# A change to a kernel

A Trainium2 kernel in raw Bass. Each change is traced through the code before it is run; then its result is given, and at the end why.

## The inputs

From the reference program:

~~~python
kernel_name = 'mk_adj_ffn_d2_adj_r2_04e87b'
~~~

The reference program's inputs, by name, type and shape:

~~~text
x: float32 [8, 1024, 128]
adj: int32 [8, 1024, 1024]
L0_gnn_W: float32 [128, 128]
L0_gnn_a: float32 [256, 1]
L0_ffn_gamma: float32 [128]
L0_ffn_beta: float32 [128]
L0_ffn_Wr: float32 [128, 8]
L0_ffn_br: float32 [8]
L0_ffn_W1: float32 [8, 128, 256]
L0_ffn_b1: float32 [8, 256]
L0_ffn_W2: float32 [8, 256, 128]
L0_ffn_b2: float32 [8, 128]
L1_gnn_W: float32 [128, 128]
L1_gnn_a: float32 [32]
L1_ffn_Wr: float32 [128, 8]
L1_ffn_br: float32 [8]
L1_ffn_ln_g: float32 [8, 128]
L1_ffn_ln_b: float32 [8, 128]
L1_ffn_W1: float32 [8, 128, 512]
L1_ffn_b1: float32 [8, 512]
L1_ffn_W2: float32 [8, 512, 128]
L1_ffn_b2: float32 [8, 128]
~~~

## The kernel

This version passes the check below. Parts that the changes do not touch are left out, as marked.

~~~python
import concourse.bass as bass
from concourse import mybir
from contextlib import ExitStack
P = 128
B, N, D = 8, 1024, 128
NT = N // P
HALF = N // 2
EPS = 1e-5
FP32, FP32R, BF16 = mybir.dt.float32, mybir.dt.float32r, mybir.dt.bfloat16
FP8, I32, U32 = mybir.dt.float8e4, mybir.dt.int32, mybir.dt.uint32
ALU = mybir.AluOpType
ACT = mybir.ActivationFunctionType
AX = mybir.AxisListType
def wait(eng, s, v):
    if not isinstance(v, int) or v > 0:
        eng.wait_ge(s, v)
# ... lines 17 to 35 left out
TB = 512
NB = B * N * 2 // TB + 7
# ... lines 38 to 41 left out
E = 8
NR = 12
EXW = 256 // P + 2 + D
# ... lines 45 to 47 left out
def router(nc, sb, sem, K, L, px, Wr, br, W1, b1, W2, b2, gamma, beta, RB, ex=None, padt=None, G=None):
    last = L == 1
    H = W1.shape[2]
    HB = H // P
    EX = HB + 2 + D
    x_sb, ident, tab = K["x"], K["ident"], K["tab"]
    rows_d, ex_d = K["xs_dram"], K["ex_dram"][L]
    S = lambda n: sem(f"r{L}_{n}")
    T = lambda n, s, d: sb(f"r{L}_{n}", s, d)
# ... lines 57 to 60 left out
    if ex is None:
        ex = T("ex", [P, E, EX], FP32)
        padt = T("padt", [P, 4, RW], FP32)
        G = T("G", [P, 2, NB, E - 1], FP32)
# ... lines 65 to 97 left out
    blk, blki = T("blk", [P, NB], FP32), T("blki", [P, NB], I32)
# ... lines 99 to 101 left out
    tb = T("tb", [P, 3, NB], FP32)
    lgp = px[0][:, 0:NT * E].rearrange("p (t e) -> p t e", e=E)
    pfx = px[1][:, 0:(NT + 1) * E].rearrange("p (t e) -> p t e", e=E)
    s_w, s_ex, s_exd, s_c, s_k, s_kd = S("w"), S("ex"), S("exd"), S("c"), S("k"), S("kd")
    s_wrg, s_bw, s_brp, s_br = S("wrg"), S("bw"), S("brp"), S("br")
    s_st, s_mv, s_v, s_vr, s_pwi, s_rs, s_nb = S("st"), S("mv"), S("v"), S("vr"), S("pwi"), S("rs"), S("nb")
    s_xl, s_dup, s_xp0, s_XTf, s_lg, s_lgr, s_lgu = S("xl"), S("dup"), S("xp0"), S("XTf"), S("lg"), S("lgr"), S("lgu")
    s_r, s_dif, s_e, s_oh, s_pp, s_pf = S("r"), S("dif"), S("e"), S("oh"), S("pp"), S("pf")
    s_meta, s_pos, s_t, s_tab, s_pad = S("meta"), S("pos"), S("t"), S("tab"), S("pad")
    s_sc = [S(f"sc{i}") for i in range(RB)]
    class R:
        pass
    def sp_setup(sp):
        sp.dma_start(wr[:, :], Wr).then_inc(s_w, 16)
        sp.dma_start(brb[:, :], br.rearrange("(o e) -> o e", o=1).to_broadcast([P, E])).then_inc(s_w, 16)
        with nc.allow_non_contiguous_dma(reason="small"):
            if not last:
                sp.dma_start(gam[:, :], gamma.rearrange("(d o) -> d o", o=1)).then_inc(s_w, 16)
                sp.dma_start(bet[:, :], beta.rearrange("(d o) -> d o", o=1)).then_inc(s_w, 16)
            for k in range(HB):
                sp.dma_start(ex[:, :, k:k + 1], b1.rearrange("e (k p) -> p e k", p=P)[:, :, k:k + 1]).then_inc(s_ex, 16)
            for v, col in ((gamma, HB), (beta, HB + 1)):
                if last:
                    sp.dma_start(ex[:, :, col:col + 1], v.rearrange("e (d o) -> d e o", o=1)).then_inc(s_ex, 16)
                else:
                    sp.dma_start(ex[:, :, col:col + 1], v.rearrange("(d e o) -> d e o", e=1, o=1).to_broadcast([P, E, 1])).then_inc(s_ex, 16)
            sp.dma_start(ex[:, :, HB + 2:EX], b2.rearrange("(o e) d -> o e d", o=1).to_broadcast([P, E, D])).then_inc(s_ex, 16)
    def sp_params(sp):
        sp.wait_ge(s_ex, 16 * (HB + 3))
        sp.dma_start(ex_d.rearrange("e p w -> p e w"), ex[:, :, :]).then_inc(s_exd, 16)
    def sp_pads(sp):
# ... lines 133 to 135 left out
        for e in range(E):
            first = sp.value_load(runi[0:1, e:e + 1], min_val=0, max_val=DUMMY)
            sp.dma_start(rows_d[bass.ds(first, TB), :].rearrange("(p r) w -> p r w", r=4), padt[:, :, :]).then_inc(s_pad, 16)
# ... lines 139 to 142 left out
    def pool_setup(pool):
        pool.iota(iotai[:, :], pattern=[[1, 16]], base=0, channel_multiplier=0).then_inc(s_c, 1)
        pool.iota(blki[:, :], pattern=[[1, NB]], base=0, channel_multiplier=0).then_inc(s_c, 1)
# ... lines 146 to 164 left out
    def pool_scatter(pool, c, k):
# ... lines 166 to 169 left out
        for t in range(NT):
            pool.indirect_dma_start(rows_d, bass.IndirectOffsetOnAxis(ap=pos[:, c % 2, k, t:t + 1], axis=0),
                                    row[:, c % RB, k, t, :], None, bounds_check=ROWS - 1, oob_is_err=False).then_inc(s_sc[c % RB], 16)
    def dve_setup(dve):
# ... lines 174 to 182 left out
        if last:
            dve.wait_ge(s_w, 32)
            dve.tensor_copy(wrg[:, :], wr[:, :]).then_inc(s_wrg, 1)
        else:
            dve.wait_ge(s_w, 64)
            dve.tensor_scalar(wrg[:, :], wr[:, :], gam[:, :], None, ALU.mult).then_inc(s_wrg, 1)
            dve.tensor_copy(betw[:, :], bet[:, :].to_broadcast([P, P])).then_inc(s_bw, 1)
        dve.wait_ge(s_k, 8)
    def dve_biases(dve):
        if not last:
# ... lines 193 to 216 left out
    def dve_choose(dve, c):
        r0 = c * NR
        io = iota[:, :].unsqueeze(1).to_broadcast([P, NT, E])
        wide = lambda a: a.unsqueeze(2).to_broadcast([P, NT, E])
        biases = brb[:, :].unsqueeze(1).to_broadcast([P, NT, E])
        dve.wait_ge(s_lgr, c + 1)
        if last:
# ... lines 224 to 247 left out
        dve.tensor_tensor(wgt[:, 0, :], top[:, 1, :], top[:, 0, :], ALU.subtract).then_inc(s_dif, 1)
        wait(dve, s_pp, c)
        dve.tensor_tensor(ohb[:, 0:NT, :], oh[:, 0, :, :], oh[:, 1, :, :], ALU.add).then_inc(s_oh, 1)
    def dve_place(dve, c):
# ... lines 252 to 264 left out
        dve.tensor_tensor(pall[:, :, :], pfs[:, 0:NT, :], run[:, :].unsqueeze(1).to_broadcast([P, NT, E]), ALU.add).then_inc(s_t, 1)
# ... lines 266 to 274 left out
    def dve_table(dve):
# ... lines 276 to 279 left out
        dve.tensor_tensor(cnt[:, :], run[:, :], run0[:, :], ALU.subtract).then_inc(s_t, 1)
        dve.tensor_copy(runi[:, :], run[:, :]).then_inc(s_t, 1)
        dve.wait_ge(s_t, t0 + 2)
        dve.tensor_tensor(over[:, :, :], cnt[:, :].unsqueeze(2).to_broadcast([P, E, 16]), m512[:, :].unsqueeze(1).to_broadcast([P, E, 16]), ALU.is_gt).then_inc(s_t, 1)
# ... lines 284 to 286 left out
        dve.tensor_tensor(cum[:, :, :], tri[:, :, :], nbk[:, :].unsqueeze(1).to_broadcast([P, E, E]), ALU.mult).then_inc(s_t, 1)
# ... lines 288 to 290 left out
        dve.tensor_tensor(G[:, 0, :, :], blk[:, :].unsqueeze(2).to_broadcast([P, NB, E - 1]), cbi[:, 0:E - 1].unsqueeze(1).to_broadcast([P, NB, E - 1]), ALU.is_ge).then_inc(s_t, 1)
        dve.tensor_tensor(tb[:, 2, :], blk[:, :], cbi[:, E - 1:E].to_broadcast([P, NB]), ALU.is_ge).then_inc(s_t, 1)
        dve.wait_ge(s_t, t0 + 8)
        dve.tensor_tensor(G[:, 1, :, :], G[:, 0, :, :], nbk[:, 0:E - 1].unsqueeze(1).to_broadcast([P, NB, E - 1]), ALU.mult).then_inc(s_t, 1)
# ... lines 295 to 297 left out
        dve.tensor_copy(tab[:, 0, :], tb[:, 0, :]).then_inc(s_t, 1)
# ... lines 299 to 307 left out
        dve.tensor_scalar(tab[:, 1, :], tb[:, 0, :], float(DUMMY), None, ALU.min).then_inc(s_tab, 1)
    def pe_setup(pe):
        if not last:
# ... lines 311 to 314 left out
    def pe_transpose(pe, c, g):
# ... lines 316 to 318 left out
        else:
            wait(pe, s_pf, c)
            if c == 0 and not last:
# ... lines 322 to 330 left out
    def pe_prefix(pe, c):
        pe.wait_ge(s_oh, 2 * c + 2)
        pe.matmul(px[1][:, 0:(NT + 1) * E], upper[:, :], ohb[:, :, :], start=True, stop=False)
        for t in range(NT):
            ins = pe.matmul(px[1][:, (t + 1) * E:(NT + 1) * E], ones[:, :], ohb[:, t, :].unsqueeze(1).to_broadcast([P, NT - t, E]), start=False, stop=(t == NT - 1))
        ins.then_inc(s_pp, 1)
    def act_normalise(act, c):
# ... lines 338 to 340 left out
        for t in range(NT):
            ins = act.activation(row[:, q, 0, t, 0:D], x_sb[:, c * NT + t, :], ACT.Identity, scale=pwo[:, v, 0, t:t + 1], bias=nb[:, v, t:t + 1])
            if t % 4 == 3:
                ins.then_inc(s_xl, 1)
    def act_copy(act, c):
        q = c % RB
        act.wait_ge(s_xl, c * 2 + 2)
        act.activation(row[:, q, 1, :, 0:D], row[:, q, 0, :, 0:D], ACT.Copy).then_inc(s_dup, 1)
    def act_evacuate(act, c, g):
        act.wait_ge(s_xp0, c * 2 + g + 1)
        wait(act, s_lg, c)
        act.activation(XTf[:, g * 512:(g + 1) * 512], px[g][:, :], ACT.Copy).then_inc(s_XTf, 1)
    def act_logits(act, c):
        act.wait_ge(s_lg, c + 1)
        wait(act, s_lgu, c)
        act.activation(lgr[:, :, :], lgp[:, :, :], ACT.Copy).then_inc(s_lgr, 1)
    def act_prefix(act, c):
        act.wait_ge(s_pp, c + 1)
        wait(act, s_t, 5 * (c - 1) + 4)
        act.activation(pfs[:, :, :], pfx[:, :, :], ACT.Copy).then_inc(s_pf, 1)
    R.sp_setup, R.sp_params, R.sp_pads = sp_setup, sp_params, sp_pads
    R.pool_setup, R.pool_roots, R.pool_gate, R.pool_scatter = pool_setup, pool_roots, pool_gate, pool_scatter
    R.dve_setup, R.dve_biases, R.dve_statistics, R.dve_shift, R.dve_choose, R.dve_place, R.dve_table = dve_setup, dve_biases, dve_statistics, dve_shift, dve_choose, dve_place, dve_table
    R.pe_setup, R.pe_transpose, R.pe_logits, R.pe_prefix = pe_setup, pe_transpose, pe_logits, pe_prefix
    R.act_normalise, R.act_copy, R.act_evacuate, R.act_logits, R.act_prefix = act_normalise, act_copy, act_evacuate, act_logits, act_prefix
    R.s_k, R.s_br, R.s_lgr, R.s_exd = s_k, s_br, s_lgr, s_exd
    return R
def phase_route(nc, sb, pb, sem, K, L, Wr, br, W1, b1, W2, b2, gamma, beta):
    px = [pb(f"r{L}_px{i}", [P, 512], FP32) for i in range(2)]
    R = router(nc, sb, sem, K, L, px, Wr, br, W1, b1, W2, b2, gamma, beta, 3)
    with nc.Block() as block:
        @block.sync
        def _(sp):
            R.sp_setup(sp)
            R.sp_params(sp)
            R.sp_pads(sp)
        @block.gpsimd
        def _(pool):
            R.pool_setup(pool)
            R.pool_roots(pool, 0)
            for c in range(B):
                if c + 1 < B:
                    R.pool_roots(pool, c + 1)
                if c:
                    R.pool_scatter(pool, c - 1, 0)
                    R.pool_scatter(pool, c - 1, 1)
                R.pool_gate(pool, c)
            R.pool_scatter(pool, B - 1, 0)
            R.pool_scatter(pool, B - 1, 1)
        @block.vector
        def _(dve):
            R.dve_setup(dve)
            R.dve_biases(dve)
            R.dve_statistics(dve, 0)
            R.dve_shift(dve, 0)
            for c in range(B):
                if c + 1 < B:
                    R.dve_statistics(dve, c + 1)
                R.dve_choose(dve, c)
                if c + 1 < B:
                    R.dve_shift(dve, c + 1)
                R.dve_place(dve, c)
            R.dve_table(dve)
        @block.tensor
        def _(pe):
            R.pe_setup(pe)
            for c in range(B):
                R.pe_transpose(pe, c, 0)
                R.pe_transpose(pe, c, 1)
                R.pe_logits(pe, c)
                R.pe_prefix(pe, c)
        @block.scalar
        def _(act):
            act.wait_ge(R.s_k, 2)
            for c in range(B):
                R.act_normalise(act, c)
                R.act_evacuate(act, c, 0)
                R.act_evacuate(act, c, 1)
                R.act_copy(act, c)
                R.act_logits(act, c)
                R.act_prefix(act, c)
def phase_blocks(nc, sb, pb, sem, K, L, Wr, br, W1, b1, W2, b2, gamma, beta):
    H = W1.shape[2]
    HB = H // P
    EX = HB + 2 + D
    NM = NB * HB
    AHEAD, SKEW, GS, XB, WB, YB, TR = 2, 2, 4, 8, 5, 3, 3
    last = L == 1
    x_sb, ident, tab = K["x"], K["ident"], K["tab"]
# ... lines 430 to 438 stand in the diff
    XTh, XTl = T("XTh", [P, TR, TB], FP32R), T("XTl", [P, TR, TB], FP32R)
    g = T("g", [P, GS, TB], FP32)
    yt = T("yt", [P, 2, 4, D], FP32)
    ys = T("ys", [P, YB, 4, D], FP32)
    yb = T("yb", [P, 2, NT, 2, D], FP32)
    hps = [pb(f"f{L}_hps{i}", [P, TB], FP32) for i in range(4)]
    ops = [pb(f"f{L}_ops{i}", [P, 4, D], FP32) for i in range(2)]
    xps = [pb(f"f{L}_xps{i}", [P, TB], FP32) for i in range(2)]
    s_X = [S(f"X{i}") for i in range(XB)]
    s_W = [S(f"W{i}") for i in range(WB)]
    s_xp, s_XT, s_XTl, s_wh, s_wl = S("xp"), S("XT"), S("XTl"), S("wh"), S("wl")
    s_h, s_g, s_y, s_yt, s_ysc = S("h"), S("g"), S("y"), S("yt"), S("ysc")
# ... lines 451 to 471 stand in the diff
            for b in range(B):
                wait(sp, s_add, 2 * (b - 1))
                sp.dma_start(yb[:, b % 2, :, :, :], y_d[b * N:(b + 1) * N, :, :].rearrange("(t p) k d -> p t k d", p=P)).then_inc(s_yl[b % 2], 16)
                if last and b:
                    sp.wait_ge(s_add, 2 * b)
                    sp.dma_start(K["out"][:, (b - 1) * NT:b * NT, :], x_sb[:, (b - 1) * NT:b * NT, :]).then_inc(s_out, 16)
            if last:
                sp.wait_ge(s_add, 2 * B)
                sp.dma_start(K["out"][:, (B - 1) * NT:B * NT, :], x_sb[:, (B - 1) * NT:B * NT, :]).then_inc(s_out, 16)
                sp.wait_ge(s_out, 16 * B)
        @block.gpsimd
        def _(pool):
            for i in range(NB):
                pool.wait_ge(s_ysc, i + 1)
                for r in range(4):
                    pool.indirect_dma_start(y_d.rearrange("n k d -> (n k) d"), bass.IndirectOffsetOnAxis(ap=Xb[:, i % XB, r, D:D + 1].bitcast(U32), axis=0),
                                            ys[:, i % YB, r, :], None, bounds_check=2 * B * N - 1, oob_is_err=False).then_inc(s_ys[i % YB], 16)
        @block.vector
        def _(dve):
            def split_x(i):
                dve.wait_ge(s_XT, 2 * i + 2)
                wait(dve, s_h, (i - TR + 1) * HB)
# ... lines 494 to 503 stand in the diff
                wait(dve, s_ys[i % YB], 64 * (i // YB))
                dve.tensor_tensor(ys[:, i % YB, :, :], yt[:, i % 2, :, :], Xb[:, i % XB, :, D + 1:D + 2].to_broadcast([P, 4, D]), ALU.mult).then_inc(s_ysc, 1)
            for i in range(AHEAD):
# ... lines 507 to 517 stand in the diff
                xb = x_sb[:, b * NT:(b + 1) * NT, :]
                dve.tensor_tensor(xb, xb, yb[:, b % 2, :, 0, :], ALU.add).then_inc(s_add, 1)
                dve.wait_ge(s_add, 2 * b + 1)
                dve.tensor_tensor(xb, xb, yb[:, b % 2, :, 1, :], ALU.add).then_inc(s_add, 1)
        @block.tensor
        def _(pe):
            def transpose_block(i):
                pe.wait_ge(s_X[i % XB], 16 * (i // XB + 1))
                wait(pe, s_XT, 2 * (i - 1))
                for r in range(4):
                    ins = pe.transpose(xps[i % 2][:, r * P:(r + 1) * P], Xb[:, i % XB, r, 0:D], ident[:, :])
                ins.then_inc(s_xp, 1)
            def hidden(m):
                i, k = m // HB, m % HB
                t, sl = i % TR, slice(k * P, (k + 1) * P)
                if k == 0:
                    pe.wait_ge(s_wl, i + 1)
                    pe.wait_ge(s_XTl, i + 1)
                wait(pe, s_g, m - 3)
                pe.matmul(hps[m % 4][:, :], w1h[:, t, sl], XTh[:, t, :], start=True, stop=False)
                pe.matmul(hps[m % 4][:, :], w1h[:, t, sl], XTl[:, t, :], start=False, stop=False)
                pe.matmul(hps[m % 4][:, :], w1l[:, t, sl], XTh[:, t, :], start=False, stop=True).then_inc(s_h, 1)
            def outputs(m):
                i, k = m // HB, m % HB
# ... lines 542 to 549 stand in the diff
            for m in range(NM + SKEW):
                if m < NM:
                    hidden(m)
                    if m % HB == 0 and m // HB + AHEAD < NB:
                        transpose_block(m // HB + AHEAD)
                if m >= SKEW:
                    outputs(m - SKEW)
        @block.scalar
# ... lines 558 to 573 stand in the diff
            for m in range(NM):
# ... lines 575 to 585 stand in the diff
    clip = sb("clip", [P, NT, N], BF16)
    mask0 = sb("mask0", [P, 2, NT, N], FP8)
    mask1 = sb("mask1", [P, 2, NT, HALF], FP8)
    xl = sb("xl", [P, NT, D], FP32)
    xT = sb("xT", [P, N], FP32)
    V = sb("V", [P, 2, NT, D + 1], FP32)
    Pt = sb("Pt", [P, 2, NT, HALF], FP32)
    u = sb("u", [P, 2, N], FP32)
    stats = sb("stats", [P, NT, 6], FP32)
    mv = sb("mv", [P, NT, 2], FP32)
    rstd = sb("rstd", [P, NT, 1], FP32)
    powc = sb("powc", [P, NT, 1], FP32)
    dcol = sb("dcol", [P, NT], FP32)
    dmax = sb("dmax", [P, 2], FP32)
    ndmax = sb("ndmax", [P, 1], FP32)
    F = sb("F", [P, 2, NT], FP32)
    Wext = sb("Wext", [P, D + 2], FP32)
    WT = sb("WT", [P, D], FP32)
    a2 = sb("a2", [P, 2], FP32)
    Wsrc = sb("Wsrc", [P, P], FP32)
    hsum = sb("hsum", [P, 2, D], FP32)
    lone = sb("lone", [P, NT], FP32)
    den = sb("den", [P, NT], FP32)
    rden = sb("rden", [P, NT], FP32)
    lr = sb("lr", [P, 2, NT], FP32)
    att = sb("att", [P, 2, NT, D], FP32)
    neg = sb("neg", [P, NT, D], FP32)
    ident, identb = K["ident"], K["identb"]
    ones = sb("ones", [P, P], FP32)
    adjT = [pb(f"adjT{i}", [P, NT, P], BF16) for i in range(2)]
    sbc = [pb(f"sbc{i}", [P, HALF], FP32) for i in range(2)]
    misc = pb("misc", [P, 512], FP32)
    HG = [(0, 3), (3, 3), (6, 2)]
    out = [pb(f"attout{i}", [P, 512], FP32) for i in range(3)]
    CE = D + 2
    scratch = raw[:, :, :].rearrange("p t j -> p (t j)").bitcast(FP32)
    R = router(nc, sb, sem, K, 0, sbc, *layer, RB=2,
               ex=att[:, :, :, :].rearrange("p s t d -> p (s t d)")[:, 0:E * EXW].rearrange("p (e w) -> p e w", w=EXW),
               padt=scratch[:, 0:4 * RW].rearrange("p (r w) -> p r w", w=RW),
               G=scratch[:, N:N + 2 * NB * (E - 1)].rearrange("p (k n e) -> p k n e", k=2, e=E - 1))
    s_x0, s_xr, s_w = sem("g0_x0"), sem("g0_xr"), sem("g0_w")
    s_raw = [sem(f"g0_raw{i}") for i in range(NT)]
    s_clip = sem("g0_clip")
    s_adjT = [sem(f"g0_adjT{i}") for i in range(2)]
    s_mask = sem("g0_mask")
    s_mst = [sem(f"g0_mst{i}") for i in range(2)]
    s_stat, s_m, s_var, s_rstd, s_xl = sem("g0_stat"), sem("g0_m"), sem("g0_var"), sem("g0_rstd"), sem("g0_xl")
    s_xp, s_xT = sem("g0_xp"), sem("g0_xT")
    s_hp, s_V = sem("g0_hp"), sem("g0_V")
    s_sbc, s_u, s_F = sem("g0_sbc"), sem("g0_u"), sem("g0_F")
    s_dm, s_dM, s_nd = sem("g0_dm"), sem("g0_dM"), sem("g0_nd")
    s_hs, s_hsum = sem("g0_hs"), sem("g0_hsum")
    s_Pt = [sem(f"g0_Pt{i}") for i in range(2)]
    s_out, s_den, s_rd, s_att, s_full = sem("g0_out"), sem("g0_den"), sem("g0_rd"), sem("g0_att"), sem("g0_full")
    s_neg, s_e, s_up = sem("g0_neg"), sem("g0_e"), sem("g0_up")
    s_setup, s_wt, s_dv = sem("g0_setup"), sem("g0_wt"), sem("g0_dv")
    x_v = x_dram.rearrange("b (t p) d -> p (b t) d", p=P)
    adj_v = adj.rearrange("b (t p) j -> b t p j", p=P)
    with nc.Block() as block:
        @block.sync
        def _(sp):
            def load(c):
                for t in range(NT):
                    wait(sp, s_clip, (c - 1) * NT + t + 1)
                    sp.dma_start(raw[:, t, :], adj_v[bass.ds(c, 1), t, :, :].rearrange("o p j -> (o p) j")).then_inc(s_raw[t], 16)
            sp.dma_start(x_sb[:, 0:NT, :], x_v[:, 0:NT, :]).then_inc(s_x0, 16)
            sp.dma_start(Wext[:, 0:D], W).then_inc(s_w, 16)
            sp.dma_start(a2[:, 0:1], a[0:D, :]).then_inc(s_w, 16)
            sp.dma_start(a2[:, 1:2], a[D:2 * D, :]).then_inc(s_w, 16)
            load(0)
            sp.dma_start(x_sb[:, NT:B * NT, :], x_v[:, NT:B * NT, :]).then_inc(s_xr, 16)
            R.sp_setup(sp)
            def step(b):
                if b < B - 2:
                    load(b + 2)
                if b == -1:
                    R.sp_params(sp)
                for hf in range(2):
                    sp.wait_ge(s_mask, (b + 1) * NT + 4 * (hf + 1))
                    sp.dma_start(mask_dram[bass.ds(b + 1, 1), :, :, hf * (HALF // 4):(hf + 1) * (HALF // 4)].rearrange("o p j i -> (o p) j i"),
# ... lines 666 to 702 left out
        def _(dve):
# ... lines 704 to 708 left out
            dve.tensor_copy(Wsrc[:, :], out[0][:, 0:1].to_broadcast([P, P])).then_inc(s_dv, 1)
# ... lines 710 to 716 left out
            def normalise(c):
                xt = lambda t: x_sb[:, bass.ds(c * NT + t, 1), :].rearrange("p o d -> p (o d)")
# ... lines 719 to 729 left out
                for t in range(NT):
                    ins = dve.tensor_scalar(xl[:, t, :], xt(t), mv[:, t, 0:1], rstd[:, t, :], ALU.subtract, ALU.mult)
# ... lines 732 to 755 left out
            def update(b, s):
# ... lines 757 to 764 left out
                xb = x_sb[:, bass.ds(b * NT, NT), :].rearrange("p t d -> p (t d)")
                dve.scalar_tensor_tensor(xb, att[:, s, :, :].rearrange("p t d -> p (t d)"), 0.0, xb, ALU.max, ALU.add).then_inc(s_up, 1)
            def update_negative(b):
                xb = x_sb[:, bass.ds(b * NT, NT), :].rearrange("p t d -> p (t d)")
# ... lines 769 to 897 left out
        def _(act):
# ... lines 899 to 906 left out
            def evacuate_xT(c, g):
                act.wait_ge(s_xp, c * 2 + g + 1)
                wait(act, s_sbc, c * 2)
                act.activation(xT[:, g * 512:(g + 1) * 512], misc[:, :], ACT.Copy).then_inc(s_xT, 1)
            def values(c, f, g):
# ... lines 912 to 914 left out
                act.activation(V[:, f, t0:t0 + n, 0:D], hv[:, :, 0:D], ACT.Copy)
                act.activation(dcol[:, t0:t0 + n], hv[:, :, D + 1], ACT.Copy).then_inc(s_V, 1)
            def total(c, f):
                act.wait_ge(s_hs, c + 1)
                wait(act, s_full, c - 1)
                act.activation(hsum[:, f, :], misc[:, 0:D], ACT.Copy).then_inc(s_hsum, 1)
            def factors(c, f):
                act.wait_ge(s_dM, c + 1)
                wait(act, s_Pt[1], c - 1)
                for hf in range(2):
                    act.wait_ge(s_sbc, c * 2 + hf + 1)
                    act.activation(u[:, f, hf * HALF:(hf + 1) * HALF], sbc[hf][:, :], ACT.Relu, bias=dmax[:, 1:2]).then_inc(s_u, 1)
                act.wait_ge(s_u, c * 3 + 2)
                act.activation(u[:, f, :], u[:, f, :], ACT.Exp, scale=-1.0).then_inc(s_u, 1)
                act.wait_ge(s_nd, c + 1)
                act.wait_ge(s_u, c * 3 + 3)
                act.activation(F[:, f, :], dcol[:, :], ACT.Exp, bias=ndmax[:, :]).then_inc(s_F, 1)
            def scale(b, s, g):
# ... lines 933 to 938 left out
                for t in range(t0, t0 + n):
                    c0 = (t - t0) * (D + 1)
                    act.activation(att[:, s, t, :], out[g][:, c0:c0 + D], ACT.Copy, scale=rden[:, t:t + 1]).then_inc(s_att, 1)
            def step(b, r, q, done, work, prepare):
                s = b % 2
                for t in range(NT):
# ... lines 945 to 950 left out
                    if t == 0 and done:
                        scale(b - 1, 1 - s, 1)
                    if t == 1 and done:
                        scale(b - 1, 1 - s, 2)
# ... lines 955 to 970 left out
                    if t == 6 and work:
                        scale(b, s, 0)
# ... lines 973 to 975 left out
def phase_gat1(nc, sb, pb, sem, K, W, a):
# ... lines 977 to 983 left out
    S = lambda n: sem(f"g1_{n}")
    T = lambda n, s, d: sb(f"g1_{n}", s, d)
# ... lines 986 to 1022 left out
    s_c, s_w, s_ws, s_mask = S("c"), S("w"), S("ws"), S("mask")
    s_st, s_m, s_var, s_rstd, s_xl, s_xp, s_xT, s_hp, s_hV = (S(n) for n in "st m var rstd xl xp xT hp hV".split())
    s_dpm, s_dM, s_nd, s_zf, s_zd, s_z, s_F, s_E = (S(n) for n in "dpm dM nd zf zd z F E".split())
    s_gv, s_g32, s_hi, s_rem, s_mid, s_G = (S(n) for n in "gv g32 hi rem mid G".split())
    s_row_ready = [S(f"row{i}") for i in range(4)]
    s_e1p, s_e1, s_e1st, s_cmp, s_cmpA, s_near, s_bp, s_Bf, s_ap, s_Af = (S(n) for n in "e1p e1 e1st cmp cmpA near bp Bf ap Af".split())
    s_prod, s_sum, s_rden, s_on, s_x = (S(n) for n in "prod sum rden on x".split())
# ... lines 1030 to 1032 left out
    def combine(eng, b, s):
# ... lines 1034 to 1038 left out
        eb = lambda k: EE[:, s, k, :, :].unsqueeze(3).to_broadcast([P, NT, NH, C])
        eng.tensor_tensor(t1[:, :, :, :], Bf[:, s, :, :, 0:C], eb(0), ALU.mult).then_inc(s_prod, 1)
        eng.tensor_tensor(t2[:, :, :, :], Af[:, s, :, :, :], Bf[:, s, :, :, C:2 * C], ALU.subtract).then_inc(s_prod, 1)
# ... lines 1042 to 1045 left out
    def add(eng, b):
# ... lines 1047 to 1049 left out
        eng.tensor_tensor(onx[:, :, :, :], t1[:, :, :, 0:HD], rden[:, :, :, :].to_broadcast([P, NT, NH, HD]), ALU.mult).then_inc(s_on, 1)
        eng.wait_ge(s_on, b + 1)
        xb = x_sb[:, bass.ds(b * NT, NT), :].rearrange("p t d -> p (t d)")
# ... lines 1053 to 1057 left out
    with nc.Block() as block:
        @block.sync
        def _(sp):
            sp.dma_start(Wext[:, 0:D], W).then_inc(s_w, 16)
            sp.dma_start(ab[:, :], a.rearrange("(o e) -> o e", o=1).to_broadcast([P, 2 * HD])).then_inc(s_w, 16)
            def load_row(b, h):
# ... lines 1064 to 1068 left out
                sp.dma_start(s_row[:, h % 4, :], rows_dram[bass.ds(b, 1), h, :].to_broadcast([P, N])).then_inc(s_row_ready[h % 4], 16)
            def step(b, s, done, work, prepare):
# ... lines 1071 to 1073 left out
                if prepare:
# ... lines 1075 to 1077 left out
                    sp.dma_start(mask[:, 1 - s, :, :].bitcast(I32),
                                 mask_dram[bass.ds(b + 1, 1), :, :, :].rearrange("o p j i -> (o p) j i")).then_inc(s_mask, 16)
# ... lines 1080 to 1082 left out
                if prepare:
                    sp.wait_ge(s_e1, (b + 1) * 2 + 2)
                    sp.dma_start(rows_dram[bass.ds(b + 1, 1), :, :].rearrange("o h n -> (o h) n"), e1T[:, :]).then_inc(s_e1st, 16)
            software_pipeline(sp, step)
        @block.gpsimd
        def _(pool):
# ... lines 1089 to 1096 left out
            def split(c, f):
# ... lines 1098 to 1100 left out
                pool.tensor_tensor(rem[:, :, :, :], g32[:, :, :, :], G[:, f, :, :, 0, :], ALU.subtract).then_inc(s_rem, 1)
                pool.wait_ge(s_mid, c + 1)
                pool.wait_ge(s_rem, c + 1)
                pool.tensor_tensor(G[:, f, :, :, 2, :], rem[:, :, :, :], G[:, f, :, :, 1, :], ALU.subtract).then_inc(s_G, 1)
# ... lines 1105 to 1119 left out
        def _(dve):
            dve.wait_ge(s_w, 32)
            for k in range(2):
                dve.tensor_tensor(wtmp[:, k, :].rearrange("p (h d) -> p h d", d=HD), Wext[:, 0:D].rearrange("p (h d) -> p h d", d=HD),
                                  ab[:, k * HD:(k + 1) * HD].unsqueeze(1).to_broadcast([P, NH, HD]), ALU.mult).then_inc(s_ws, 1)
# ... lines 1125 to 1127 left out
            def normalise_at(c, n):
                xt = lambda t: x_sb[:, bass.ds(c * NT + t, 1), :].rearrange("p o d -> p (o d)")
# ... lines 1130 to 1139 left out
                if n == NORM:
                    dve.wait_ge(s_rstd, c + 1)
                    wait(dve, s_xp, c * 2)
                    for t in range(NT):
                        ins = dve.tensor_scalar(xl[:, t, :], xt(t), mv[:, t, 0:1], rstd[:, t:t + 1], ALU.subtract, ALU.mult)
                        if t % 4 == 3:
                            ins.then_inc(s_xl, 1)
            def prepare_at(c, f, n):
# ... lines 1148 to 1158 left out
                if n == EXPONENTS:
                    dve.wait_ge(s_dM, c + 1)
                    mx = dmax[:, :].unsqueeze(1).to_broadcast([P, NT, NH])
                    wait(dve, s_F, c * 2)
                    wait(dve, s_E, c * 2)
                    dve.tensor_tensor(zz[:, 0, :, :], e2, mx, ALU.subtract).then_inc(s_zf, 1)
# ... lines 1165 to 1170 left out
                    for k in range(2):
                        dve.tensor_tensor(zz[:, 1 + k, :, :], zz[:, 1 + k, :, :], zz[:, 3, :, :], ALU.subtract).then_inc(s_z, 1)
                if n == SCALED:
# ... lines 1174 to 1176 left out
                    for k in range(2):
                        fk = FF[:, k, :, :].unsqueeze(3)
                        dve.tensor_tensor(g32[:, :, :, k * C:k * C + HD], hV[:, :, 0:D].rearrange("p t (h d) -> p t h d", d=HD),
                                          fk.to_broadcast([P, NT, NH, HD]), ALU.mult).then_inc(s_gv, 1)
# ... lines 1181 to 1287 left out
        def _(act):
            def compare(b, s, h):
# ... lines 1290 to 1294 left out
                for j in range(BY_DVE[h], NT):
                    ins = act.activation(near[:, h % 4, j, :], s_row[:, h % 4, :], ACT.Relu, scale=STEEP, bias=steep[:, s, j, h:h + 1], saturate=False)
                ins.then_inc(s_cmpA, 1)
            def evacuate_at(c, f, n):
                if n in EVAC_XT:
# ... lines 1300 to 1302 left out
                    act.activation(xT[:, f, g * 512:(g + 1) * 512], misc[:, :], ACT.Copy).then_inc(s_xT, 1)
            def prepare_at(c, f, n):
                if n == EVAC_E1:
                    wait(act, s_e1st, c * 16)
                    for g in range(2):
                        act.wait_ge(s_e1p, c * 2 + g + 1)
                        act.activation(e1T[:, g * 512:(g + 1) * 512], e1_ps[g][:, :], ACT.Copy).then_inc(s_e1, 1)
                if n == FACTORS:
# ... lines 1311 to 1313 left out
                    act.activation(FF[:, 0, :, :], zz[:, 0, :, :], ACT.Exp, bias=K["lift"][:, :]).then_inc(s_F, 1)
                    act.activation(FF[:, 1, :, :], zz[:, 0, :, :], ACT.Exp, bias=K["lift"][:, :], scale=ALPHA).then_inc(s_F, 1)
# ... lines 1316 to 1319 left out
                if n == HIGH:
# ... lines 1321 to 1324 left out
                    act.activation(G[:, f, :, :, 0, :], g32[:, :, :, :], ACT.Copy).then_inc(s_hi, 1)
                if n == MIDDLE:
                    act.wait_ge(s_rem, c + 1)
                    act.activation(G[:, f, :, :, 1, :], rem[:, :, :, :], ACT.Copy).then_inc(s_mid, 1)
# ... lines 1329 to 1340 left out
def build(nc, A, out, stop=9):
    outer = ExitStack()
    with outer:
        sem = lambda n: outer.enter_context(nc.semaphore(n))
        keep = lambda n, s, d: outer.enter_context(nc.sbuf_tensor(n, s, d))
        K = dict(x=keep("x_sb", [P, B * NT, D], FP32), mask_dram=nc.dram_tensor("mask_dram", (B, P, NT, N // 4), I32, kind="Internal").ap(),
                 ident=keep("ident", [P, P], FP32), identb=keep("identb", [P, P], BF16), lift=keep("lift", [P, 1], FP32))
        K["rows_dram"] = nc.dram_tensor("rows_dram", (B, 8, N), FP32, kind="Internal").ap()
        K["xs_dram"] = nc.dram_tensor("xs_dram", (ROWS, RW), FP32, kind="Internal").ap()
        K["y_dram"] = nc.dram_tensor("y_dram", (B * N, 2, D), FP32, kind="Internal").ap()
        K["ex_dram"] = [nc.dram_tensor(f"ex{L}_dram", (E, P, H // P + 2 + D), FP32, kind="Internal").ap() for L, H in ((0, 256), (1, 512))]
        K["tab"] = keep("tab", [P, 2, NB], I32)
        K["out"] = out.rearrange("b (t p) d -> p (b t) d", p=P)
        K["rmax"] = bass.bass_isa.ReduceOp.max
# ... lines 1355 to 1366 left out
        def phase(f, *args):
            with ExitStack() as ctx:
                sb = lambda n, s, d: ctx.enter_context(nc.sbuf_tensor(n, s, d))
                pb = lambda n, s, d: ctx.enter_context(nc.psum_tensor(n, s, d))
# ... lines 1371 to 1377 left out
        layers = [[A[f"L{L}_ffn_" + n] for n in ("Wr", "br", "W1", "b1", "W2", "b2") + (("gamma", "beta"), ("ln_g", "ln_b"))[L]] for L in range(2)]
# ... lines 1379 to 1398 left out
~~~

## The check

Each version is built for the chip and then run in the instruction-level simulator with its race detector on. The run must end, and the outputs must be finite and agree with the reference within bounds. A version can fail by a data race, a semaphore race, a deadlock, NaN or inf, wrong values, a read of memory that it has not written, or a refusal by the build. The simulator fills memory that was never written with NaN and refuses most reads of bytes that still belong to an earlier tile. The race detector takes semaphore waits and drains, with what follows from them, as order. Queue order serves between TensorE's matmuls and transposes, except in the row-tile case below; on another engine it does not order a compute instruction's write after an earlier compute instruction's read, whatever the distance. It also counts as data races, when nothing orders them, two engines on one PSUM bank and 32-partition quadrant, reads included; two matmuls from different row tiles of one tiling mode into one bank and quadrant; and two Pool instructions in which different Q7 cores both read or both write the same 16 partitions, the cores being counted from each operand's start partition. A wait on an engine's compute instruction covers its earlier compute instructions. Most reads of SBUF or PSUM bytes last written under another tensor's name are refused, padding included.

## Change 1, to the kernel above

~~~diff
--- before.py
+++ after.py
@@ -430,9 +430,14 @@
     rows_d, y_d, ex_d = K["xs_dram"], K["y_dram"], K["ex_dram"][L]
     S = lambda n: sem(f"f{L}_{n}")
     T = lambda n, s, d: sb(f"f{L}_{n}", s, d)
-    w1 = T("w1", [P, WB, H], FP32)
-    w2 = T("w2", [P, WB, HB, D], FP32)
-    ex = T("ex", [P, WB, EX], FP32)
+    resident = not last
+    WN = E if resident else WB
+    w1 = T("w1", [P, WN * H], FP32)
+    w2 = T("w2", [P, WN * H], FP32)
+    exa = T("exa", [P, WN * EX], FP32)
+    w2b = T("w2b", [P, 4, HB, D], FP32) if resident else w2[:, :].rearrange("p (n k d) -> p n k d", k=HB, d=D)
+    ex = T("exb", [P, 4, EX], FP32) if resident else exa[:, :].rearrange("p (n w) -> p n w", w=EX)
+    WR = 4 if resident else WB
     w1h, w1l = T("w1h", [P, TR, H], FP32R), T("w1l", [P, TR, H], FP32R)
     Xb = T("Xb", [P, XB, 4, RW], FP32)
     XTf = T("XTf", [P, 2, TB], FP32)
@@ -451,21 +456,31 @@
     s_ys = [S(f"ys{i}") for i in range(YB)]
     s_yl = [S(f"yl{i}") for i in range(2)]
     s_add, s_out = S("add"), S("out")
+    s_all, s_ex, s_w2 = S("all"), S("ex"), S("w2")
     with nc.Block() as block:
         @block.sync
         def _(sp):
             def load_block(i):
-                e = sp.value_load(tab[0:1, 0, i:i + 1], min_val=0, max_val=E - 1)
+                if not resident:
+                    e = sp.value_load(tab[0:1, 0, i:i + 1], min_val=0, max_val=E - 1)
                 first = sp.value_load(tab[0:1, 1, i:i + 1], min_val=0, max_val=DUMMY)
                 if i >= XB:
                     sp.wait_ge(s_ys[(i - XB) % YB], 64 * ((i - XB) // YB + 1))
                 sp.dma_start(Xb[:, i % XB, :, :], rows_d[bass.ds(first, TB), :].rearrange("(p r) w -> p r w", r=4)).then_inc(s_X[i % XB], 16)
+                if resident:
+                    return
                 if i >= WB:
                     sp.wait_ge(s_yt, i - WB + 1)
-                sp.dma_start(w1[:, i % WB, :], W1[bass.ds(e, 1), :, :].rearrange("o p h -> (o p) h")).then_inc(s_W[i % WB], 16)
+                slot = slice((i % WB) * H, (i % WB + 1) * H)
+                sp.dma_start(w1[:, slot], W1[bass.ds(e, 1), :, :].rearrange("o p h -> (o p) h")).then_inc(s_W[i % WB], 16)
                 sp.dma_start(ex[:, i % WB, :], ex_d[bass.ds(e, 1), :, :].rearrange("o p w -> (o p) w")).then_inc(s_W[i % WB], 16)
-                sp.dma_start(w2[:, i % WB, :, :], W2[bass.ds(e, 1), :, :].rearrange("o (k p) d -> p (o k) d", p=P)).then_inc(s_W[i % WB], 16)
-            for i in range(NB):
+                sp.dma_start(w2b[:, i % WB, :, :], W2[bass.ds(e, 1), :, :].rearrange("o (k p) d -> p (o k) d", p=P)).then_inc(s_W[i % WB], 16)
+            if resident:
+                load_block(0)
+                sp.dma_start(exa[:, :].rearrange("p (e w) -> p e w", w=EX), ex_d.rearrange("e p w -> p e w")).then_inc(s_all, 16)
+                sp.dma_start(w1[:, :].rearrange("p (e h) -> p e h", h=H), W1.rearrange("e p h -> p e h")).then_inc(s_all, 16)
+                sp.dma_start(w2[:, :].rearrange("p (n d) -> p n d", d=D), W2.rearrange("e (k p) d -> p (e k) d", p=P)).then_inc(s_all, 16)
+            for i in range(1 if resident else 0, NB):
                 load_block(i)
             for i in range(YB):
                 sp.wait_ge(s_ys[i], 64 * (NB // YB))
@@ -494,10 +509,16 @@
                 dve.tensor_tensor(XTl[:, i % TR, :], XTf[:, i % 2, :], XTh[:, i % TR, :], ALU.subtract).then_inc(s_XTl, 1)
             def split_w(i):
                 dve.wait_ge(s_wh, i + 1)
-                dve.tensor_tensor(w1l[:, i % TR, :], w1[:, i % WB, :], w1h[:, i % TR, :], ALU.subtract).then_inc(s_wl, 1)
+                if resident:
+                    e = dve.value_load(tab[0:1, 0, i:i + 1], min_val=0, max_val=E - 1)
+                    wait(dve, s_y, (i - WR + 1) * HB)
+                    dve.tensor_copy(w2b[:, i % WR, :, :].rearrange("p k d -> p (k d)"), w2[:, bass.ds(e * H, H)]).then_inc(s_w2, 1)
+                    dve.tensor_tensor(w1l[:, i % TR, :], w1[:, bass.ds(e * H, H)], w1h[:, i % TR, :], ALU.subtract).then_inc(s_wl, 1)
+                else:
+                    dve.tensor_tensor(w1l[:, i % TR, :], w1[:, (i % WB) * H:(i % WB + 1) * H], w1h[:, i % TR, :], ALU.subtract).then_inc(s_wl, 1)
             def gate_block(i):
                 dve.wait_ge(s_y, (i + 1) * HB)
-                b2b = ex[:, i % WB, HB + 2:EX].unsqueeze(1).to_broadcast([P, 4, D])
+                b2b = ex[:, i % WR, HB + 2:EX].unsqueeze(1).to_broadcast([P, 4, D])
                 wait(dve, s_ysc, i - 1)
                 dve.tensor_tensor(yt[:, i % 2, :, :], ops[i % 2][:, :, :], b2b, ALU.add).then_inc(s_yt, 1)
                 dve.wait_ge(s_yt, i + 1)
@@ -507,11 +528,11 @@
                 split_w(i)
                 split_x(i)
             for i in range(NB):
-                if i + AHEAD < NB:
-                    split_x(i + AHEAD)
-                    split_w(i + AHEAD)
                 if i:
                     gate_block(i - 1)
+                if i + AHEAD < NB:
+                    split_w(i + AHEAD)
+                    split_x(i + AHEAD)
             gate_block(NB - 1)
             for b in range(B):
                 dve.wait_ge(s_yl[b % 2], 16 * (b // 2 + 1))
@@ -542,8 +563,10 @@
                 pe.wait_ge(s_g, m + 1)
                 if k == 0:
                     wait(pe, s_yt, i - 1)
+                    if resident:
+                        pe.wait_ge(s_w2, i + 1)
                 for r in range(4):
-                    ins = pe.matmul(ops[i % 2][:, r, :], g[:, m % GS, r * P:(r + 1) * P], w2[:, i % WB, k, :], start=(k == 0 and r == 0), stop=(k == HB - 1 and r == 3))
+                    ins = pe.matmul(ops[i % 2][:, r, :], g[:, m % GS, r * P:(r + 1) * P], w2b[:, i % WR, k, :], start=(k == 0 and r == 0), stop=(k == HB - 1 and r == 3))
                 ins.then_inc(s_y, 1)
             for i in range(AHEAD):
                 transpose_block(i)
@@ -558,16 +581,27 @@
         def _(act):
             def split_x(i):
                 act.wait_ge(s_xp, i + 1)
-                act.wait_ge(s_W[i % WB], 48 * (i // WB + 1))
-                scale, bias = ex[:, i % WB, HB:HB + 1], ex[:, i % WB, HB + 1:HB + 2]
+                if resident:
+                    act.wait_ge(s_ex, i + 1)
+                else:
+                    act.wait_ge(s_W[i % WB], 48 * (i // WB + 1))
+                scale, bias = ex[:, i % WR, HB:HB + 1], ex[:, i % WR, HB + 1:HB + 2]
                 wait(act, s_h, (i - TR + 1) * HB)
                 act.activation(XTh[:, i % TR, :], xps[i % 2][:, :], ACT.Identity, scale=scale, bias=bias).then_inc(s_XT, 1)
                 wait(act, s_XTl, i - 1)
                 act.activation(XTf[:, i % 2, :], xps[i % 2][:, :], ACT.Identity, scale=scale, bias=bias).then_inc(s_XT, 1)
             def split_w(i):
-                act.wait_ge(s_W[i % WB], 48 * (i // WB + 1))
-                wait(act, s_h, (i - TR + 1) * HB)
-                act.activation(w1h[:, i % TR, :], w1[:, i % WB, :], ACT.Copy).then_inc(s_wh, 1)
+                if resident:
+                    act.wait_ge(s_all, 48)
+                    e = act.value_load(tab[0:1, 0, i:i + 1], min_val=0, max_val=E - 1)
+                    wait(act, s_yt, i - WR + 1)
+                    act.activation(ex[:, i % WR, :], exa[:, bass.ds(e * EX, EX)], ACT.Copy).then_inc(s_ex, 1)
+                    wait(act, s_h, (i - TR + 1) * HB)
+                    act.activation(w1h[:, i % TR, :], w1[:, bass.ds(e * H, H)], ACT.Copy).then_inc(s_wh, 1)
+                else:
+                    act.wait_ge(s_W[i % WB], 48 * (i // WB + 1))
+                    wait(act, s_h, (i - TR + 1) * HB)
+                    act.activation(w1h[:, i % TR, :], w1[:, (i % WB) * H:(i % WB + 1) * H], ACT.Copy).then_inc(s_wh, 1)
             for i in range(AHEAD):
                 split_w(i)
                 split_x(i)
@@ -575,11 +609,11 @@
                 i, k = m // HB, m % HB
                 act.wait_ge(s_h, m + 1)
                 wait(act, s_y, m - GS + 1)
-                act.activation(g[:, m % GS, :], hps[m % 4][:, :], ACT.Gelu, bias=ex[:, i % WB, k:k + 1]).then_inc(s_g, 1)
+                act.activation(g[:, m % GS, :], hps[m % 4][:, :], ACT.Gelu, bias=ex[:, i % WR, k:k + 1]).then_inc(s_g, 1)
                 if k == 0 and i + AHEAD < NB:
+                    split_w(i + AHEAD)
+                if k == HB // 2 and i + AHEAD < NB:
                     split_x(i + AHEAD)
-                if k == HB // 2 and i + AHEAD < NB:
-                    split_w(i + AHEAD)
 def phase_gat0(nc, sb, pb, sem, K, x_dram, adj, W, a, layer):
     x_sb, mask_dram = K["x"], K["mask_dram"]
     raw = sb("raw", [P, NT, N], I32)
~~~

### Trace

1. Hunks in order.
 - Allocation: `resident` is true for L=0 only. w1, w2 and exa become flat. L=0 gains w2b and "exb", each with 4 slots. WR is 4 or 5.
 - SP: new s_all; s_ex and s_w2 are declared beside it. L=0 loads all experts once and load_block returns after Xb. L=1 uses flat slices.
 - DVE split_w: register-indexed copy to w2b and w1l. gate_block uses `i % WR`.
 - DVE loop: gate_block now comes first, then split_w, then split_x, in both layers.
 - PE outputs: waits s_w2 and reads w2b.
 - ACT: split_x waits s_ex, split_w copies exa to ex, and Gelu takes its bias from `i % WR`.
 - ACT loop: split_w at k=0, split_x at k=HB//2.

2. Shapes. For L=0, H=256, HB=2, EX=132. w1 holds 8*256=2048 floats and w2 the same. Because D=P, HB*D=H, so an expert's w2 is also H wide. "e (k p) d -> p (e k) d" merges e (stride H*D) with k (stride P*D), and H*D=HB*P*D, so the merge is legal, giving n=16 against 2048/128=16. Expert e, chunk k lands at e*256+k*128, which is what `w2[:, bass.ds(e * H, H)]` reads. At e=7 the ranges end at 2048 for weights and 1056 for exa, exactly inside. For L=1, w1 is 5*512 and slot i%5 is `(i % WB) * H`; the w2 view gives [5,4,128]. The layout is right.

3. Space. L=0 weights take 8192+8192+4224+4096+2112=26816 B, plus w1h/w1l 6144 B, giving 32960. L=1 takes 10240+10240+2680, plus 12288, giving 35448. The other tiles of the phase do not grow with L in the printed lines, and L=1 keeps its old size, so L=0 stays below a total that already fits.

4. Who writes before the first read? exa, w1 and w2 are each written by one DMA, +16 each, total 48. ACT waits `s_all, 48`, the full count of all three. DVE reads w1 and w2 after `s_wh, i + 1`, an ACT increment behind that wait. The full count means landed data for DMAs, as the Trainium skill's DMA page states. exb is written by ACT in full width. tab was finished in the preceding phase, which SP already relied on; its direct reads by DVE and ACT are of the same words.

5. Does ACT read its own ex copy too soon? Queue order is not enough for a pointer scalar. split_x has `act.wait_ge(s_ex, i + 1)` before scale and bias, and Gelu of block i comes after split_x(i). DVE's b2b read follows s_y, which follows s_g, which follows that wait. Closed.

6. Can ex slot i%4 be overwritten while block i-4 uses it? ACT waits `s_yt, i - WR + 1` = i-3. Block 4 waits 1, so gate 0 has made its addition with b2b. That addition waited s_y 2, hence s_g 2, hence both Gelus of block 0 and the earlier split_x reads. Block 20 waits 17 (gate 16); block 38 waits 35 (gate 34). Blocks 0 to 3 touch fresh slots. The same-engine write after read is covered by this semaphore chain.

7. Can w2b slot i%4 be overwritten early? DVE waits `s_y, (i - WR + 1) * HB`: block 4 waits 2, exactly outputs m=0,1; block 38 waits 70, outputs through block 34. PE waits `s_w2, i + 1` at k=0; k=1 follows it. Closed in both directions.

8. w1h slot i%3: ACT waits s_h (i-2)*HB, the end of block i-3. w1l has no such wait on DVE, but its s_wh wait comes after ACT's s_h wait, so it inherits the order. XTh has its s_h wait on ACT and XTl its own on DVE. XTf slot i%2 waits s_XTl i-1, covering block i-2. Swapping split_w and split_x removes none of these.

9. Does putting gate_block first deadlock DVE? At DVE trip i, gate(i-1) needs s_y i*HB, reached at PE step m=i*HB+1. That step needs splits of block i, made in DVE trip i-2. For HB=2, i=5: gate 4 needs s_y 10, PE step 11, hidden(11) in block 5, split at trip 3. Block 6, needed at step 12, was split at trip 4. For HB=4, gate 4 needs step 21, still block 5. At i=1, step HB+1 needs block 1, split in the prologue. No cycle comes from this edge.

10. ACT's new wait. At block i, k=0, split_w(i+2) needs s_yt i-1, gate(i-2) in DVE trip i-1. That gate needs PE step (i-1)*HB+1. ACT has already finished Gelu i*HB, beyond what that PE step needs. DVE trips through i-2 need w1h and XT of block i, issued by ACT during block i-2. For i=5: s_yt 4, gate 3, s_y 8, PE step 9, while ACT stands past Gelu 10. It proceeds.

11. split_x moved to k=1 for HB=2 (k=2 for HB=4 is where the old split_w stood). PE transposes block i+2 after hidden(i*HB), waiting s_XT 2*(i+1), which ACT supplied in block i-2. ACT then waits s_xp i+3 and s_XTl i+1, the latter from DVE trip i-2. PE first needs block i+2 at step (i+2)*HB, well after. At the end, i=36 prepares block 38; i=37,38 prepare nothing; gate(38) follows PE's two SKEW trips.

12. SP. L=0 load_block(i) waits only on s_ys of block i-8, the scatter that also follows transpose and gate, so Xb reuse keeps its guard. s_ys totals 64*13 per slot with NB=39. L=1 still waits s_yt i-4; gate(i-5) follows both w1 readers, and the new DVE order keeps w1l(i-5) ahead of it.

13. PSUM. ops reuse still waits s_yt i-1, xps waits s_XT, hps waits s_g; no engine pair gains a shared bank. Operands: ACT and DVE take SBUF FP32 with register offsets along the free dimension, partition dimension intact. Semaphores rise by 3 per layer, 6 in all; printed names sum to about 234, though left-out lines may add some.

14. Weighing. No printed order is broken. The riskiest new access is ACT overwriting ex slot i%4 under DVE and ACT readers, closed by `wait(act, s_yt, i - WR + 1)`; next is w2b, closed by the s_y wait. The residual doubt is the semaphore total and build-side handling of register offsets on DVE and ACT. The forecast is a pass.

Verdict before the run: it passes the check (chance of passing: 85 in 100).

### Result

The version passed the check. It also gave the right result on a Trainium2 chip.

## Why change 1 passed

A near version deadlocked:

~~~text
DeadlockException: Deadlock detected!
simulate(): machine quiescent with 21 timeline(s) still parked — deadlock:
  Core 0: ACT waits for DVE, DVE waits for ACT.
  The program has branches, so an instruction said to be still to come may never run.
  Core 0: ACT is stuck at I-23650 (FusedRegOps, just before kernel.py:599): f0_yt (Sem122) is 0 and must be >= 1. DVE I-6528 (TensorTensor, kernel.py:523) would add 1, but comes 7 instructions after I-6508, where DVE is stuck; 38 more instructions would add to it.
[cut]
~~~

From that version to this one (the hunks that bear on the fault; one other is left out):

~~~diff
--- before.py
+++ after.py
@@ -436,7 +436,7 @@
     w2 = T("w2", [P, WN * H], FP32)
     exa = T("exa", [P, WN * EX], FP32)
-    w2b = T("w2b", [P, TR, HB, D], FP32) if resident else w2[:, :].rearrange("p (n k d) -> p n k d", k=HB, d=D)
-    ex = T("exb", [P, TR, EX], FP32) if resident else exa[:, :].rearrange("p (n w) -> p n w", w=EX)
-    WR = TR if resident else WB
+    w2b = T("w2b", [P, 4, HB, D], FP32) if resident else w2[:, :].rearrange("p (n k d) -> p n k d", k=HB, d=D)
+    ex = T("exb", [P, 4, EX], FP32) if resident else exa[:, :].rearrange("p (n w) -> p n w", w=EX)
+    WR = 4 if resident else WB
     w1h, w1l = T("w1h", [P, TR, H], FP32R), T("w1l", [P, TR, H], FP32R)
     Xb = T("Xb", [P, XB, 4, RW], FP32)
@@ -529,9 +529,8 @@
                 split_x(i)
             for i in range(NB):
-                if i + AHEAD < NB:
-                    split_w(i + AHEAD)
                 if i:
                     gate_block(i - 1)
                 if i + AHEAD < NB:
+                    split_w(i + AHEAD)
                     split_x(i + AHEAD)
             gate_block(NB - 1)
@@ -596,6 +595,6 @@
                     act.wait_ge(s_all, 48)
                     e = act.value_load(tab[0:1, 0, i:i + 1], min_val=0, max_val=E - 1)
-                    wait(act, s_yt, i - TR + 1)
-                    act.activation(ex[:, i % TR, :], exa[:, bass.ds(e * EX, EX)], ACT.Copy).then_inc(s_ex, 1)
+                    wait(act, s_yt, i - WR + 1)
+                    act.activation(ex[:, i % WR, :], exa[:, bass.ds(e * EX, EX)], ACT.Copy).then_inc(s_ex, 1)
                     wait(act, s_h, (i - TR + 1) * HB)
                     act.activation(w1h[:, i % TR, :], w1[:, bass.ds(e * H, H)], ACT.Copy).then_inc(s_wh, 1)
~~~

The easiest break was the new wait before ACT recycles a slot of "exb". ACT runs `split_w(i + AHEAD)` at k=0 of block i.

The near version had `WR = TR` = 3. Preparing block 3 during block 1, ACT waited `wait(act, s_yt, i - TR + 1)`, which is `s_yt` >= 1, to come from gate 0. On DVE, trip 1 ran `split_w(3)` before `gate_block(0)`. Its `dve.wait_ge(s_wh, i + 1)` needs 4, and ACT makes that increment only after its `s_yt` wait. This matches the message: `f0_yt` is 0 and must be >= 1, and I-6528 comes 7 instructions after I-6508, where DVE is stuck. That I-6508 is the `s_wh` wait is likely, since the message does not name it.

In the passing version `gate_block(i - 1)` stands before `split_w(i + AHEAD)`. With `WR = 4`, block 3 waits for 0 and block 4 for 1. By count either edit alone opens this cycle: the order puts gate 0 ahead of the `s_wh` wait, and four slots ask for a gate one block older. Neither was run alone. The deciding rule comes from the code's queue orders and semaphore counts, and the message confirms it: a wait must not need an increment queued behind a wait for an increment that the waiter makes only after its own wait.

The trace in hindsight. The forecast was right. Steps 9 and 10 decided it: for HB=2 and i=5, gate 3 needs `s_y` 8, which PE reaches at step 9, while ACT has issued Gelu 10; DVE reaches gate 3 in trip 4, before `split_w(6)`. Step 14 ranks the slot overwrite as riskiest; the near run shows the wait guarding it could itself deadlock, which step 10 had traced. The counts recompute: 32960 and 35448 B, NB=39, 64*13, and 234 printed semaphore names. Step 4 on `tab` and step 13 on the semaphore total rested partly on left-out lines. The build and run settle the doubts about the semaphore total and about register offsets on DVE and ACT.

To carry over. When a change adds slot-reuse waits between two engines that prepare blocks ahead, write both queues out for the first reused slot and check that the awaited increment does not sit behind a wait for an increment that the waiting engine makes only after its own wait. Count slots and lookahead together with the order of the two calls in the loop.
